# A change to a kernel

A Trainium2 kernel in raw Bass. Each change is traced through the code before it is run; then its result is given, and at the end why.

## The inputs

From the reference program:

~~~python
kernel_name = 'mk_gnn_resnorm_d1_gnn_r8_23a17b'
~~~

The reference program's inputs, by name, type and shape:

~~~text
x: float32 [12500, 160]
src: int32 [400000]
dst: int32 [400000]
edge_attr_4: float32 [400000, 4]
edge_attr_64: float32 [400000, 64]
node_vec1: float32 [12500, 1]
L0_gnn_lin1_ws: float32 [64, 64]
L0_gnn_lin1_wv: float32 [32, 32]
L0_gnn_fc_w1: float32 [64, 64]
L0_gnn_fc_w2: float32 [64, 224]
L0_gnn_sc_ws: float32 [64, 96]
L0_gnn_sc_wv: float32 [32, 32]
L0_gnn_lin2_ws: float32 [96, 96]
L0_gnn_lin2_wv: float32 [128, 32]
~~~

## The kernel

This version passes the check below. Parts that the changes do not touch are left out, as marked.

~~~python
from contextlib import ExitStack
import numpy as np
import concourse.bass as bass
from concourse import mybir
F32 = mybir.dt.float32
I32 = mybir.dt.int32
ALU = mybir.AluOpType
ACT = mybir.ActivationFunctionType
AX = mybir.AxisListType
ds = bass.ds
P = 128
N, E = 12500, 400000
S, V, HID = 64, 32, 64
F = S + 3 * V
SO = S + V
WN = 2 * S + 3 * V
PW = 14 * V
K4 = 4
AW = F
TW = AW - P
EPS = 1e-5
TILES = 3128
EP = TILES * P
QT = 4
QUADS = TILES // QT
W = 32
W8 = 8
CHECKS = 15
RING = 8
ROUNDS = QUADS // RING
REST = QUADS - ROUNDS * RING
GROUP = 2
PRING = 4
# ... lines 34 to 43 left out
NBLK = (N + P - 1) // P
REAL = -(-E // P)
LAST_REAL = REAL - (QUADS - 1) * QT
EARLY_QUAD = QUADS - 2
SPARE_FREE = QUADS - REST + 2
assert 0 < LAST_REAL <= QT and REST == 6 and ROUNDS == NBLK - 1
LASTN = N - (NBLK - 1) * P
CB = 4
SLOTS = 8
# ... lines 53 to 59 left out
HIGH = V * (PICK[2][0] + 5 * PICK[2][1] - 1)
assert LOW_STEP >= AW and HIGH >= V * (PICK[3][0] + 5 * PICK[3][1])
CHUNKS = K4 * F // P
CHUNKED = NBLK // CB * CB
XW = F + 1
HCHUNKS = NBLK // CB
# ... lines 66 to 75 left out
C_S = C_W * SO ** -0.5
# ... lines 77 to 108 left out
def setup_block(nc, io, m):
    with ExitStack() as ctx:
        def sb(name, shape, dt=F32):
            return ctx.enter_context(nc.sbuf_tensor(name, shape, dt))
        def sem(name):
            return ctx.enter_context(nc.semaphore(name))
# ... lines 115 to 117 left out
        assert at_left + 2 * QUADS <= (TILES - E4_FIRST) * K4
# ... lines 119 to 140 left out
        l2s = sb("l2s", [P, 3, SO])
# ... lines 142 to 145 left out
        stage_s = sb("stage_s", [S, S])
        stage_sc = sb("stage_sc", [S, SO])
        tbase = sb("tbase", [P, TILES], I32)
        qbase = sb("qbase", [P, QUADS], I32)
        qfirst = sb("qfirst", [P, QUADS], I32)
        delta = later[:, at_left:at_left + QUADS - 1]
        after = later[:, at_left + QUADS:at_left + 2 * QUADS - 2]
        ext = sb("ext", [P, 14])
        iotr = sb("iotr", [P, ROUNDS - 1], I32)
        fence = sb("fence", [P, ROUNDS - 1])
        bad = sb("bad", [P, CHECKS])
        badn = sb("badn", [1, 1])
        psl = [ctx.enter_context(nc.psum_tensor(f"psl{i}", [P, 512], F32)) for i in range(2)]
# ... lines 159 to 193 left out
        rest = N - HCHUNKS * CB * P
        done = CB * HCHUNKS
        block = ctx.enter_context(nc.Block())
        loads = [(stage_sc[:], io["sc_ws"])]
        for i in range(K4):
            r = slice(V * i, V * i + V)
            loads += [(l2s[r, :, :], io["lin2_ws"].rearrange("(q r) d -> r q d", r=V)),
                      (l2v[r, :, :], io["lin2_wv"].rearrange("(q r) d -> r q d", r=V))]
        for i in range(3):
            loads.append((scv[V * i:V * i + V, :], io["sc_wv"]))
        late = []
        for half in range(2):
            r = slice(S * half, S * half + S)
            at = 0
            for src, width in W_ORDER:
                late.append((m.fc2[r, 256 * half + at:256 * half + at + width], io["fc_w2"][:, src:src + width]))
                at += width
            late.append((m.fc1[r, r], io["fc_w1"]))
        n_w, n_fcw = 16 * len(loads), 16 * len(late)
        @block.sync
        def _(sp):
            sp.dma_start(stage_s[:], io["lin1_ws"]).then_inc(s_lin1, 16)
            for i in range(K4):
                sp.dma_start(l1v[V * i:V * i + V, :], io["lin1_wv"]).then_inc(s_lin1, 16)
            def load_x(c, width):
# ... lines 219 to 221 left out
                sp.dma_start(xa[:, c % SLOTS, 0:width], io["xaT"][:, c * CB * P:c * CB * P + width]).then_inc(s_xin[c % SLOTS], 16)
                sp.dma_start(xz[:, c % SLOTS, :], io["xzT"][:, c * P:c * P + P]).then_inc(s_xin[c % SLOTS], 16)
            def load_dst(half):
                tiles = slice(TILES // 2 * half, TILES // 2 * half + TILES // 2)
                sp.dma_start(m.dst[:, tiles], io["dstT"][:, tiles]).then_inc(s_dst[half], 16)
                sp.dma_start(tbase[:, tiles], io["tile_base"][:, tiles].to_broadcast([P, TILES // 2])).then_inc(s_dst[half], 16)
            load_x(0, CB * P)
            sp.dma_start(a_rows[:], io["aP"]).then_inc(s_a, 16)
            sp.dma_start(m.a[:], io["aT"]).then_inc(s_a, 16)
            for c in range(1, HCHUNKS):
# ... lines 232 to 236 left out
                if c == 9:
                    for j in range(QT):
                        sp.dma_start(qbase[W * j:W * j + W, :], io["quad_base"][j:j + 1, :].to_broadcast([W, QUADS])).then_inc(s_bases, 16)
                    sp.dma_start(qfirst[:], io["quad_base"][0:1, :].to_broadcast([P, QUADS])).then_inc(s_bases, 16)
            load_x(HCHUNKS, rest)
            sp.dma_start(m.e4[:, 0:E4_FIRST, :], io["e4T"][:, 0:E4_FIRST, :]).then_inc(s_edge, 16)
            sp.wait_ge(s_fc, 1)
            sp.sem_inc(s_tick, 1)
            for dst, src in late:
                sp.dma_start(dst, src).then_inc(s_fcw, 16)
# ... lines 247 to 250 left out
        def _(pool):
# ... lines 252 to 256 left out
            nc.gpsimd.iota(iotr[:], pattern=[[P, ROUNDS - 1]], base=P, channel_multiplier=0).then_inc(s_iota, 1)
            nc.gpsimd.iota(m.spare[:], pattern=[[1, 1]], base=SPARE, channel_multiplier=1).then_inc(s_iota, 1)
            for dst, src in loads:
                pool.dma_start(dst, src).then_inc(s_w, 16)
            pool.wait_ge(s_src, 16)
            for t in range(AHEAD * QT):
                nc.gpsimd.indirect_dma_start(
                    out=xg[:, t, :], out_offset=None, in_=io["xg"],
                    in_offset=bass.IndirectOffsetOnAxis(ap=m.src[:, t:t + 1], axis=0)).then_inc(s_xrow[t // QT], 16)
# ... lines 266 to 269 left out
        def _(dve):
            step = [0]
            def then(ins):
                ins.then_inc(s_dve, 1)
# ... lines 274 to 280 left out
            nc.vector.tensor_scalar(lw1[0:S, 0:S], stage_s[:], S ** -0.5, None, ALU.mult)
            for i in range(2, K4):
                r = slice(V * i, V * i + V)
                nc.vector.tensor_scalar(lw1[r, r], l1v[r, :], V ** -0.5, None, ALU.mult)
            for i in range(K4):
                r = slice(V * i, V * i + V)
                last = nc.vector.tensor_scalar(lw1z[r, r], l1v[r, :], V ** -0.5, None, ALU.mult)
            last.then_inc(s_lw, 1)
            def high_part(n, kind, c):
# ... lines 290 to 300 left out
                if blocks == CB:
                    nc.vector.tensor_scalar(out[:, CB - 1, 0:P], psr[n % 3][:, P:2 * P], scale[:, CB - 1, :], None, ALU.mult)
                nc.vector.tensor_tensor(out[:, :, P:F], psr[n % 3][:, 0:V * blocks].rearrange("p (b c) -> p b c", c=V),
                                        scale.to_broadcast([P, blocks, V]), ALU.mult).then_inc(s_highcp, 1)
            def identity():
                dve.wait_ge(s_iota, 7)
                then(nc.vector.tensor_copy(iotf[:], iot[:]))
                nc.vector.tensor_scalar(m.ident[:], iotf[:], 0.0, None, ALU.is_equal).then_inc(s_ident, 1)
                nc.vector.tensor_scalar(m.earlier[:], iotf[:], 0.0, None, ALU.is_lt)
                nc.vector.tensor_copy(m.win[:], iotw[:])
                nc.vector.tensor_copy(rowp[:], iotp[:]).then_inc(s_row, 1)
            def clear():
# ... lines 313 to 318 stand in the diff
                then(nc.vector.tensor_copy(place[:, 0:2], psp))
                nc.vector.tensor_scalar(dist[:], m.win[:], place[:, 0:1], None, ALU.subtract)
                then(nc.vector.tensor_copy(far[:], iotk[:]))
                then(nc.vector.tensor_scalar(far[:], far[:], place[:, 1:2], 1e6, ALU.not_equal, ALU.mult))
                then(nc.vector.tensor_tensor(m.shift[:], dist[:].unsqueeze(1).to_broadcast([P, K4, W]),
                                             far[:].unsqueeze(2).to_broadcast([P, K4, W]), ALU.add))
                nc.vector.tensor_scalar(m.ahalf[:], m.a[:], 0.5, None, ALU.mult)
            def axis(t, r, i):
# ... lines 327 to 333 stand in the diff
            def lin2_weights(k):
                for n, (part, to, scale) in enumerate(lin2_rows()):
                    if n // 5 != k:
                        continue
                    r, chunk = slice(V * (n % 4), V * (n % 4) + V), m.w5[:, n // 4, :]
                    if to is None:
                        nc.vector.tensor_scalar(chunk[r, 0:SO], l2s[r, part, :], scale, None, ALU.mult)
                    else:
                        nc.vector.tensor_scalar(axis(chunk[:, SO:2 * SO], r, to), l2v[r, part, :], scale, None, ALU.mult)
            def quarter(k):
                return slice(TILES // 4 * k, TILES // 4 * k + TILES // 4)
# ... lines 345 to 352 left out
            def earlier_starts():
                nc.vector.memset(m.off[:, 1, 0:1], -1e6)
                nc.vector.tensor_tensor(m.off[:, 1, 1:QUADS], qbase[:, 0:QUADS - 1], qfirst[:, 1:QUADS], ALU.subtract)
            def window_steps():
                nc.vector.tensor_tensor(delta, qfirst[:, 1:QUADS], qfirst[:, 0:QUADS - 1], ALU.subtract)
                nc.vector.tensor_tensor(fence[:], tbase[:, (2 * RING + 1) * QT:TILES:RING * QT], iotr[:], ALU.subtract)
            def quad_reach():
                then(nc.vector.tensor_tensor(after, qbase[:, 0:QUADS - 2], qfirst[:, 2:QUADS], ALU.subtract))
# ... lines 361 to 436 left out
        def _(pe):
            pe.wait_ge(s_ones, 1)
            def keep_warm(columns):
                nc.tensor.matmul(psf[:, 0:columns], ones[:], wide[:, 0:columns], start=True, stop=True)
            for n in range(6):
                keep_warm(512)
# ... lines 443 to 446 left out
            def last_axis(n, blocks, last):
                r = slice(0, V * blocks)
                return nc.tensor.matmul(psr[n % 3][:, r], last[r, :], lw1z[r, r], start=True, stop=True)
            def turn(j):
                pe.wait_ge(s_xrow[j], 16 * QT)
                for t in range(QT):
                    nc.tensor.matmul(pxt[:, P * t:P * t + P], xg[:, QT * j + t, 0:P], m.ident[:], start=True, stop=True,
                                     is_transpose=True, skip_group_check=True)
                pe.wait_ge(s_xlast, j + 1)
                nc.tensor.matmul(pxz[:, 0:P], xlast[:], m.ident[:], start=True, stop=True,
                                 is_transpose=True, skip_group_check=True).then_inc(s_xps, 1)
            for n, (kind, c) in enumerate(UNITS):
# ... lines 459 to 462 left out
                if kind == "h":
                    if n < WARM_UNITS:
                        keep_warm(256)
                    pe.wait_ge(s_xin[c % SLOTS], 32 * (c // SLOTS + 1))
                    left, last = xa[:, c % SLOTS, :], xz[:, c % SLOTS, :]
                else:
                    pe.wait_ge(s_xcp, c + 1)
                    pe.wait_ge(s_xzcp, c + 1)
                    left, last = xt[:], xzt[:]
# ... lines 472 to 474 left out
                for b in range(min(blocks, CB - 1)):
                    ins = rows_of(n, b, LASTN if blocks == 2 and b == 1 else P, left)
                ins.then_inc(s_low, 1)
# ... lines 478 to 481 left out
                last_axis(n, blocks, last).then_inc(s_high, 1)
                if n == 2:
                    pe.wait_ge(s_row, 1)
                    for k in range(2):
                        ins = nc.tensor.matmul(psp[:, k:k + 1], rowp[:, k, :], ones[0:1, 0:1], start=True, stop=True)
                    ins.then_inc(s_place, 1)
# ... lines 488 to 491 left out
        def _(act):
            act.dma_start(m.src[:, 0:SRC_FIRST], io["srcT"][:, 0:SRC_FIRST]).then_inc(s_src, 16)
            act.dma_start(m.es[:], io["esP"][:, 0:2 * CH]).then_inc(m.es_loaded, 16)
# ... lines 495 to 497 left out
            def low_half(n, kind, c):
# ... lines 499 to 502 left out
                for b in range(2 if (kind, c) == ("h", HCHUNKS) else CB - 1):
                    width = LASTN if (kind, c) == ("h", HCHUNKS) and b == 1 else P
                    r = slice(0, width)
# ... lines 506 to 510 left out
                    ins = nc.scalar.activation(out, psl[n % 2][r, P * b:P * b + P], ACT.Copy, scale=scale)
                ins.then_inc(s_lowcp, 1)
            def store(c):
# ... lines 514 to 520 left out
                else:
                    act.dma_start(m.h[done * P:done * P + P, :], hrow[:, c % SLOTS, 0, :]).then_inc(s_hout[c % SLOTS], 16)
                    act.dma_start(m.h[done * P + P:N, :], hrow[0:LASTN, c % SLOTS, 1, :]).then_inc(s_hout[c % SLOTS], 16)
            for n, (kind, c) in enumerate(UNITS):
                if x_unit(n + 1):
                    act.wait_ge(s_xps, UNITS[n + 1][1] + 1)
                    nc.scalar.activation(xt[:], pxt[:], ACT.Copy).then_inc(s_xcp, 1)
# ... lines 528 to 532 left out
def edge_block(nc, io, m):
    with ExitStack() as ctx:
        def sb(name, shape, dt=F32):
            return ctx.enter_context(nc.sbuf_tensor(name, shape, dt))
        def sem(name):
            return ctx.enter_context(nc.semaphore(name))
# ... lines 539 to 543 left out
        tsum = sb("tsum", [P, 2, 512])
        shifts = sb("shifts", [P, PRING, 2, K4, W])
        aggsb = sb("aggsb", [P, 2, AW])
        ag = sb("nag", [P, K4 * AW])
        xin = sb("nxin", [P, F + 2 * P])
        turned = sb("turned", [P, CHUNKS, P])
        act_s = sb("act_s", [P, S])
# ... lines 551 to 558 left out
        before = sb("before", [P, P])
# ... lines 560 to 564 left out
        psw = [ctx.enter_context(nc.psum_tensor(f"psw{b}", [P, QT, 256], F32)) for b in range(2)]
        psx = ctx.enter_context(nc.psum_tensor("psx", [P, 2 * CH], F32))
        pst = ctx.enter_context(nc.psum_tensor("pst_e", [P, 512], F32))
        psd = ctx.enter_context(nc.psum_tensor("psd", [P, 512], F32))
        psg = ctx.enter_context(nc.psum_tensor("psg", [P, 512], F32))
# ... lines 570 to 581 left out
        rows_loaded = [sem(f"rows_loaded{p}") for p in range(PLACES)]
        pad_cleared = sem("pad_cleared")
        hot_ready = sem("hot_ready")
        prod_ready = sem("prod_ready")
        shifts_ready = sem("shifts_ready")
        tiles_summed = sem("tiles_summed")
        tsum_copied = sem("tsum_copied")
        quad_summed = sem("quad_summed")
# ... lines 590 to 595 stand in the diff
        n_gate = sem("n_gate")
        n_mul = sem("n_mul")
        n_res = sem("n_res")
        n_stats = sem("n_stats")
        n_aggr = sem("n_aggr")
        n_var = sem("n_var")
        n_std = sem("n_std")
        n_rstd = sem("n_rstd")
# ... lines 604 to 623 left out
        def weigh(out, w, vec, blocks, frm, axes, n):
# ... lines 625 to 631 left out
            ev = vec[:, :, S + V * axes.start:S + V * axes.stop].rearrange("p t (i c) -> p t i c", c=V)
            return nc.vector.tensor_tensor(out, w_part, ev, ALU.mult)
        def all_products(out, w, vec, n):
            weigh(out, w, vec, (B5X, B5Y, B5Z), S, range(0, 3), n)
            weigh(out, w, vec, (B4X, B4Y), S + V, range(0, 2), n)
            weigh(out, w, vec, (B4Z,), S + V, range(2, 3), n)
            weigh(out, w, vec, (B3X, B3X + 1, B3X + 2), S + 2 * V, range(0, 3), n)
            w2 = out[:, :, V * B2A:V * B2A + 2 * S].rearrange("p t (b s c) -> p t b s c", s=2, c=V)[:, :, :, 0, :]
            halves = "p t (b c) -> p t b c"
            nc.vector.tensor_tensor(w2, w[:, :, 0:S].rearrange(halves, c=V), vec[:, :, 0:S].rearrange(halves, c=V), ALU.mult)
            return nc.vector.tensor_tensor(out[:, :, V * B1A:V * B1A + S], w[:, :, S + 3 * V:WN], vec[:, :, 0:S], ALU.mult)
        def work_bufs(o, y, yn, small, small2):
            o.y, o.yn = y, yn
            o.act_s, o.vec_s = small[:, 0:S], small[:, S:S + 3 * V]
# ... lines 646 to 648 left out
        def input_bufs(o, sums, inputs, turned_sums):
            o.ag, o.xin, o.turned = sums, inputs, turned_sums
            o.xr, o.xs, o.xv = inputs[:, 0:F], inputs[0:S, F:F + P], inputs[0:3 * V, F + P:F + 2 * P]
            return o
        def psum_bufs(o, four, last, lin):
            o.four, o.last, o.lin = four, last, lin
            return o
        main = psum_bufs(input_bufs(Shared(), ag[:], xin[:], turned[:]), psx[:], psx[:, 0:P], psx[:, 0:2 * SO])
        main.y, main.yn, main.act_s, main.vec_s = y, yn[:], act_s[:], vec_s[:]
        main.tanh_g, main.gate, main.stats, main.aggr, main.rstd = tanh_g[:], gate, stats[:], aggr[:], rstd[:]
        late = psum_bufs(input_bufs(Shared(), ag[:], xin[:], turned[:]), psx[:], psx[:, 0:P], psx[:, 0:2 * SO])
        work_bufs(late, gsum[:, 0:F], gsum[:, F:2 * F], gsum[:, 2 * F:3 * F], gsum[:, 3 * F:4 * F])
        def spare_bufs(v):
            def slots(x, z):
                return rows[:, 16 * v + x:16 * v + z, :].rearrange("p k f -> p (k f)")
            at, work = 16 * v + (8 if v else 4), 16 * v + (4 if v else 7)
            o = input_bufs(Shared(), slots(0, K4), slots(at - 16 * v, at - 16 * v + 3)[:, 0:F + 2 * P],
# ... lines 666 to 671 stand in the diff
        def _(sp):
            miss = sp.value_load(m.misses[0:1, 0:1], min_val=0, max_val=CHECKS * P)
# ... lines 674 to 688 stand in the diff
                sp.dma_start(io["out"][ds(k * P, width), :], bufs.yn[0:width, :]).then_inc(n_out, 16)
            def round_of(R, quads, loading, storing):
                if loading:
                    sp.wait_ge(agg_stored[0], 16 * ((RING // 2) * R + 1))
                    sp.sem_inc(loads_seen, 1)
                    node_load(R - 2, P, main, 0, storing)
# ... lines 695 to 702 stand in the diff
                if storing and quads == RING:
                    node_store(R - 3, P, main)
            def load_sources():
                sp.dma_start(m.src[:, SRC_FIRST:TILES], io["srcT"][:, SRC_FIRST:TILES]).then_inc(src_loaded, 16)
            with sp.If(miss == 0):
                load_sources()
                round_of(2, RING, True, False)
                with sp.Fori(3, ROUNDS) as R:
                    round_of(R, RING, True, True)
                round_of(ROUNDS, REST, True, True)
                for b in range(2):
                    sp.wait_ge(agg_stored[b], 16 * (QUADS // 2))
                sp.sem_inc(loads_seen, 1)
                node_sums(NBLK - 1, LASTN, spare[1], 2)
                node_store(ROUNDS - 3, P, main)
                node_store(ROUNDS - 2, P, late)
                node_store(NBLK - 2, P, spare[0])
                node_store(NBLK - 1, LASTN, spare[1])
                sp.wait_ge(n_out, 16 * NBLK)
            with sp.Else():
                load_sources()
                sp.wait_ge(g_zero, 1)
                with sp.Fori(0, AGG_ROWS // P) as b:
                    sp.dma_start(m.agg[ds(b * P, P), :], gsum[:]).then_inc(g_cleared, 16)
                sp.wait_ge(g_cleared, 16 * (AGG_ROWS // P))
                def tile(q, u, first):
# ... lines 729 to 731 left out
                    h = S * (u % 2)
                    sp.dma_start(es[0:S, 0:P], io["esP"][h:h + S, ds(q * CH + P * (u // 2), P)]).then_inc(g_es, 16)
                    sp.dma_start(dstrow[:], io["dst"][ds(QT * q + u, 1), :].to_broadcast([P, P])).then_inc(g_dst, 16)
                for u in range(QT):
                    tile(0, u, u == 0)
                with sp.Fori(1, QUADS) as q:
# ... lines 738 to 745 left out
                node_load(NBLK - 1, LASTN, main, 0, True)
                node_store(NBLK - 1, LASTN, main)
                sp.wait_ge(n_out, 16 * NBLK)
        @block.gpsimd
        def _(pool):
# ... lines 751 to 754 left out
            def gather(q, j, summed):
# ... lines 756 to 761 left out
                nc.gpsimd.indirect_dma_start(
                    out=rows[:, p * QT + j, :], out_offset=None, in_=m.h,
                    in_offset=bass.IndirectOffsetOnAxis(ap=m.src[:, t:t + 1], axis=0)).then_inc(rows_loaded[p], 16)
# ... lines 765 to 770 left out
            with pool.If(miss == 0):
                for q in range(AHEAD, QUADS):
                    for j in range(QT if q < QUADS - 1 else LAST_REAL):
# ... lines 774 to 787 left out
        def _(act):
            miss = act.value_load(m.misses[0:1, 0:1], min_val=0, max_val=CHECKS * P)
            def load(r):
                act.dma_start(es[:], io["esP"][:, ds(r * (2 * CH), 2 * CH)]).then_inc(es_loaded, 16)
            def load_edges(q):
# ... lines 793 to 796 left out
                tiles = slice(E4_FIRST + q * E4_PIECE, E4_FIRST + (q + 1) * E4_PIECE)
                act.dma_start(m.e4[:, tiles, :], io["e4T"][:, tiles, :]).then_inc(e4_loaded, 16)
# ... lines 799 to 805 left out
            def copy_out(q, i, b, free):
# ... lines 807 to 809 left out
                for k in range(K4):
                    r = slice(W * k, W * k + W)
                    ins = nc.scalar.activation(aggsb[r, b, :], joined(psg[r, :], k), ACT.Copy)
                ins.then_inc(agg_copied, 1)
            bases = [act.alloc_register(f"base{u}") for u in range(RING)]
            def load_bases(R, quads):
                act.load(bases[0:quads], m.base[0:1, ds(R * RING, quads)])
            def store(q, i, b, u, free):
                at = act.snap(bases[u], min_val=0, max_val=N - 1)
                act.wait_ge(agg_copied, q + 1)
# ... lines 820 to 825 left out
                act.dma_start(m.agg[ds(at, W), :].rearrange("n (k c) -> k n c", k=K4),
                              aggsb[:, b, :]).then_inc(agg_stored[b], 16)
            def copy_tiles(q, b):
                act.wait_ge(tiles_summed, q + 1)
                nc.scalar.activation(tsum[:, b, 0:PW], pst[:, 0:PW], ACT.Copy).then_inc(tsum_copied, 1)
            def node_copy(k, width, bufs):
                act.wait_ge(n_turned, 2 * k + 1)
                src = bufs.four.rearrange("p (c n) -> p c n", c=4)[:, :, 0:width]
                nc.scalar.activation(bufs.turned[:, 0:4, 0:width], src, ACT.Copy).then_inc(n_freed, 1)
# ... lines 835 to 840 stand in the diff
                act.sem_inc(n_tick, 1)
                nc.scalar.activation(bufs.act_s[r, :], bufs.lin[r, 0:S], ACT.Silu, scale=m.a[r, col])
                nc.scalar.activation(bufs.tanh_g[r, :], bufs.lin[r, S:SO], ACT.Tanh, scale=m.ahalf[r, col])
                nc.scalar.activation(bufs.vec_s[r, :], bufs.lin[r, SO:2 * SO], ACT.Copy, scale=m.a[r, col]).then_inc(n_freed, 1)
            def node_std(k, width, bufs):
                act.wait_ge(n_var, k + 1)
                nc.scalar.activation(bufs.rstd[0:width, :], bufs.rstd[0:width, :], ACT.Sqrt).then_inc(n_std, 1)
            def round_of(R, quads, first, turning, gating, edges=False):
                rest = quads < RING
                for u in range(quads):
                    i, b = R * (RING // 2) + u // 2, u % 2
                    if b == 0 and not (rest and u == quads - 2):
                        activate(i + 1, True, not (rest and u == quads - 4))
                    if gating and u == 1:
                        node_gates(R - 3, P, main)
                    if turning and u == (3 if rest else 5):
                        node_copy(R - 2, P, main)
                    if turning and u == (4 if rest else 7):
                        node_copy_last(R - 2, P, main)
                    if u or not first:
                        copy_out(R * RING + u - 1, i - 1 + b, 1 - b, not first or u >= 3)
# ... lines 862 to 869 stand in the diff
                        load_edges(u)
                    if gating and u == 6:
                        node_std(R - 3, P, main)
            with act.If(miss == 0):
                activate(0, False, True)
                round_of(0, RING, True, False, False)
                round_of(1, RING, False, False, False, True)
                round_of(2, RING, False, True, False)
                for R in range(3, ROUNDS):
                    round_of(R, RING, False, True, True)
# ... lines 880 to 890 stand in the diff
                node_std(NBLK - 2, P, spare[0])
                node_std(NBLK - 1, LASTN, spare[1])
            with act.Else():
                for q in range(E4_PIECES):
                    load_edges(q)
                with act.Fori(0, TILES) as t:
                    act.wait_ge(g_hid, t + 1)
                    nc.scalar.activation(hid[0:S, 0:P], psx[0:S, 0:P], ACT.Silu,
                                         scale=HID ** -0.5).then_inc(g_act, 1)
                    act.wait_ge(g_sum, t + 1)
                    for h, bank in enumerate((pst, psd)):
                        ins = nc.scalar.activation(gsum[:, 2 * AW * h:2 * AW * h + 2 * AW], bank[:, 0:2 * AW], ACT.Copy)
                    ins.then_inc(g_copy, 1)
                def node_all(k, width):
                    node_copy(k, width, main)
                    node_copy_last(k, width, main)
                    node_gates(k, width, main)
# ... lines 908 to 910 left out
                node_all(NBLK - 1, LASTN)
        @block.vector
        def _(dve):
            miss = dve.value_load(m.misses[0:1, 0:1], min_val=0, max_val=CHECKS * P)
            def window_hits(I, u):
                tiles = ds((I * RING + u) * QT, 2 * QT)
# ... lines 917 to 919 left out
            def products(I, u, tiles=QT):
# ... lines 921 to 928 left out
                nc.vector.tensor_tensor(
                    sel[:, q % PRING, :, :, :], hot[:, u // 2 % 2, QT * b:QT * b + QT, :].unsqueeze(2).to_broadcast([P, QT, K4, W8]),
                    m.e4[:, ds(q * QT, QT), :].unsqueeze(3).to_broadcast([P, QT, K4, W8]), ALU.mult)
# ... lines 932 to 942 left out
                nc.vector.tensor_tensor(
                    shifts[:, q % PRING, :, :, :].rearrange("p h k n -> p h (k n)"),
                    shift.unsqueeze(1).to_broadcast([P, 2, P]),
                    m.off[:, :, ds(q, 1)].to_broadcast([P, 2, P]),
                    ALU.is_equal).then_inc(shifts_ready, 1)
            def node_residual(k, width, bufs, following):
                r = slice(0, width)
                vec = bufs.y[r, S:F].rearrange("p (d i) -> p d i", i=3)
                dve.wait_ge(n_freed, 3 * k + 3)
                if following:
                    dve.wait_ge(n_norm, k)
                nc.vector.tensor_scalar(bufs.gate[r, :], bufs.tanh_g[r, :], 0.5, 0.5, ALU.mult, ALU.add).then_inc(n_gate, 1)
                nc.vector.tensor_tensor(bufs.y[r, 0:S], bufs.act_s[r, :], bufs.xr[r, 0:S], ALU.add)
                dve.wait_ge(n_gate, k + 1)
                nc.vector.tensor_tensor(vec, bufs.vec_s[r, :].rearrange("p (d i) -> p d i", i=3),
                                        bufs.gate[r, :].unsqueeze(2).to_broadcast([width, V, 3]), ALU.mult).then_inc(n_mul, 1)
                dve.wait_ge(n_mul, k + 1)
                nc.vector.tensor_tensor(bufs.y[r, S:F], bufs.y[r, S:F], bufs.xr[r, S:F], ALU.add).then_inc(n_res, 1)
# ... lines 961 to 971 left out
            def node_normalise(k, width, bufs, stored):
                r = slice(0, width)
# ... lines 974 to 979 left out
                nc.vector.tensor_scalar(bufs.yn[r, :], bufs.y[r, :], bufs.aggr[r, 0:1], bufs.rstd[r, :], ALU.subtract, ALU.mult).then_inc(n_norm, 1)
# ... lines 981 to 988 left out
            def round_of(R, quads, first, finishing, stored):
                for u in range(quads):
                    products(R, u, LAST_REAL if quads < RING and u == quads - 1 else QT)
                    if finishing and u == 2:
                        node_residual(R - 3, P, main, stored)
                    if finishing and u == 3:
                        node_stats(R - 3, P, main)
                    if finishing and u == 4:
                        node_moments(R - 3, P, main)
                    if finishing and u == 5:
                        node_variance(R - 3, P, main)
                    if finishing and u == 7:
                        node_normalise(R - 3, P, main, stored)
            with dve.If(miss == 0):
# ... lines 1003 to 1013 left out
                for I in range(E4_ROUNDS, ROUNDS):
                    round_of(I, RING, False, True, True)
                round_of(ROUNDS, REST, False, True, True)
                node_finish(ROUNDS - 2, P, late, False)
                node_finish(NBLK - 2, P, spare[0], False)
                node_finish(NBLK - 1, LASTN, spare[1], False)
                node_normalise(ROUNDS - 3, P, main, True)
                node_normalise(ROUNDS - 2, P, late, False)
                node_normalise(NBLK - 2, P, spare[0], False)
                node_normalise(NBLK - 1, LASTN, spare[1], False)
            with dve.Else():
# ... lines 1025 to 1028 left out
                with dve.Fori(0, TILES) as t:
                    step = [0]
                    def then(ins):
                        ins.then_inc(g_step, 1)
# ... lines 1033 to 1036 left out
                    nc.vector.tensor_tensor(same[:], dstrow[:], m.dst[:, ds(t, 1)].to_broadcast([P, P]), ALU.is_equal).then_inc(g_step, 1)
                    step[0] += 1
                    nc.vector.tensor_copy(idx[:, 0:1], m.src[:, ds(t, 1)]).then_inc(g_idx, 1)
                    dve.wait_ge(g_step, t * STEPS + step[0])
                    then(nc.vector.tensor_tensor(before[:], same[:], m.earlier[:], ALU.mult))
                    then(nc.vector.tensor_reduce(nbefore[:, 0:1], before[:], AX.X, ALU.max))
                    then(nc.vector.tensor_tensor(rowf[:, 0:1], m.spare[:], m.dst[:, ds(t, 1)], ALU.subtract))
                    then(nc.vector.tensor_tensor(rowf[:, 1:2], rowf[:, 0:1], nbefore[:, 0:1], ALU.mult))
                    then(nc.vector.tensor_tensor(row[:], rowf[:, 1:2], m.dst[:, ds(t, 1)], ALU.add))
                    for k in range(K4):
                        nc.vector.tensor_tensor(gsel[:, k, :], same[:], m.e4[:, ds(t, 1), k].to_broadcast([P, P]), ALU.mult)
# ... lines 1048 to 1054 left out
                node_all(NBLK - 1, LASTN, True)
        @block.tensor
        def _(pe):
# ... lines 1058 to 1061 left out
            def weights(r, b):
                if b == 0:
                    pe.wait_ge(hid_ready, r + 1)
                for c in range(2):
                    at = CH * b + P * c
                    ins = nc.tensor.matmul(psw[b][:, 2 * c:2 * c + 2, 0:WN], hid[:, at:at + P],
                                           m.fc2[:].rearrange("p (t w) -> p t w", t=2)[:, :, 0:WN], start=True, stop=True)
                ins.then_inc(w_ready, 1)
            def sum_tiles(q):
                pe.wait_ge(prod_ready, q + 1)
                for j in range(QT):
                    ins = nc.tensor.matmul(pst[W * j:W * j + W, 0:PW], sel[:, q % PRING, j, :, :], prod[:, q % PRING, j, :],
                                           start=True, stop=True, tile_position=(0, W * j))
                ins.then_inc(tiles_summed, 1)
            def combine(q, b, before):
                pe.wait_ge(tsum_copied, q + 1)
                pe.wait_ge(shifts_ready, q + 1)
                for h in range(1 + before):
                    sums = tsum[:, b ^ h, :]
                    low = sums[:, LOW_AT:LOW_AT + 2 * LOW_STEP].rearrange("p (s c) -> p s c", s=2)[:, :, 0:AW]
                    nc.tensor.matmul(psg[0:2 * W, 0:2 * AW].rearrange("p (s c) -> p s c", s=2), shifts[:, q % PRING, h, 0:2, :], low,
                                     start=(h == 0), stop=(h == before), tile_position=(0, 0))
                    ins = nc.tensor.matmul(psg[2 * W:P, 0:HIGH], shifts[:, q % PRING, h, 2:K4, :], sums[:, 0:HIGH],
                                           start=(h == 0), stop=(h == before), tile_position=(0, 2 * W))
                ins.then_inc(quad_summed, 1)
            def node_turn(k, width, bufs, c, landed):
                pe.wait_ge(n_in[c], landed)
                eye = m.ident[0:width, 0:width]
                for n in range(4):
                    ins = nc.tensor.matmul(bufs.four[:, P * n:P * n + width], bufs.ag[0:width, P * n:P * n + P], eye, start=True,
                                           stop=True, is_transpose=True, skip_group_check=True)
                ins.then_inc(n_turned, 1)
            def node_turn_last(k, width, bufs):
                pe.wait_ge(n_freed, 3 * k + 1)
                nc.tensor.matmul(bufs.last[:, 0:width], bufs.ag[0:width, 4 * P:5 * P], m.ident[0:width, 0:width], start=True,
                                 stop=True, is_transpose=True, skip_group_check=True).then_inc(n_turned, 1)
            def node_lin(k, width, bufs):
# ... lines 1099 to 1111 stand in the diff
                    q, i, b = R * RING + u, R * (RING // 2) + u // 2, u % 2
                    if not (rest and u == quads - 1):
                        weights(i + b, 1 - b)
                    if b == 0 and not (rest and u == quads - 2):
                        if gating and u in (0, 2):
                            pe.wait_ge(n_freed, 3 * R - (6 if u else 7))
                        if turning and u == 6:
                            pe.wait_ge(n_freed, 3 * R - 5)
                        hidden(i + 1)
                    if gating and u == 1:
                        node_lin(R - 3, P, main)
                    if turning and u == (3 if rest else 5):
                        if rest:
                            pe.wait_ge(n_freed, 3 * R - 6)
                        node_turn(R - 2, P, main, 0, 32 * (R - 1))
                    if turning and u == (4 if rest else 7):
                        node_turn_last(R - 2, P, main)
# ... lines 1129 to 1136 stand in the diff
                round_of(0, RING, True, False, False)
                round_of(1, RING, False, False, False)
                round_of(2, RING, False, True, False)
                for R in range(3, ROUNDS):
# ... lines 1141 to 1154 stand in the diff
                        t = q * QT + u
                        pe.wait_ge(g_es, 16 * (t + 1))
                        nc.tensor.matmul(psx[:, 0:P], m.fc1[0:S, :], es[0:S, 0:P], start=True, stop=True).then_inc(g_hid, 1)
                        pe.wait_ge(g_act, t + 1)
                        nc.tensor.matmul(psw[0][:, 0, 0:WN], hid[0:S, 0:P], m.fc2[0:S, 0:WN], start=True, stop=True).then_inc(g_w, 1)
                        pe.wait_ge(g_prod, t + 1)
                        for k in range(K4):
                            at = AW * (k % 2)
                            ins = nc.tensor.matmul((pst, psd)[k // 2][:, at:at + AW], gsel[:, k, :], picked(prod[:, 0, 0, :], k),
                                                   start=True, stop=True, skip_group_check=True)
                        ins.then_inc(g_sum, 1)
                def node_all(k, width, following):
                    if following:
                        pe.wait_ge(n_freed, 3 * k)
                    node_turn(k, width, main, 0, 32 * (k + 1))
                    node_turn_last(k, width, main)
                    node_lin(k, width, main)
# ... lines 1172 to 1174 left out
                node_all(NBLK - 1, LASTN, True)
def build(nc, io):
    with ExitStack() as ctx:
        def sb(name, shape, dt=F32):
            return ctx.enter_context(nc.sbuf_tensor(name, shape, dt))
# ... lines 1180 to 1182 left out
        m.src = sb("src_cols", [P, TILES], I32)
# ... lines 1184 to 1186 left out
        m.base = sb("window_base", [1, QUADS], I32)
        m.off = sb("tile_offset", [P, 2, QUADS])
        m.misses = sb("misses", [1, 1], I32)
        m.a = sb("a_cols", [P, NBLK])
        m.ahalf = sb("a_half", [P, NBLK])
        m.ident = sb("ident", [P, P])
        m.earlier = sb("earlier", [P, P])
        m.win = sb("win", [P, W])
        m.shift = sb("shift", [P, K4, W])
# ... lines 1196 to 1202 stand in the diff
        m.es_loaded = ctx.enter_context(nc.semaphore("es_loaded"))
        m.rows = sb("rows", [P, PLACES * QT, F])
        m.prod = sb("prod", [P, PRING, QT, PW])
        m.h_stored = [ctx.enter_context(nc.semaphore(f"h_stored{c}")) for c in range(SLOTS)]
        m.h_stores = [16 * (len(range(c, HCHUNKS, SLOTS)) + (2 if c == HCHUNKS % SLOTS else 0)) for c in range(SLOTS)]
        setup_block(nc, io, m)
        edge_block(nc, io, m)
def kernel(x, src, dst, edge_attr_4, edge_attr_64, node_vec1, L0_gnn_lin1_ws, L0_gnn_lin1_wv, L0_gnn_fc_w1,
# ... lines 1211 to 1213 left out
    x, src, dst = np.asarray(x), np.asarray(src), np.asarray(dst)
# ... lines 1215 to 1217 left out
    src, dst = padded(src, src[-1:]), padded(dst, dst[-1:])
    e4, es = padded(e4, np.zeros_like(e4[:1])), padded(es, np.zeros_like(es[:1]))
    xT = np.concatenate([x[:, :S].T, x[:, S:].reshape(N, V, 3).transpose(2, 1, 0).reshape(3 * V, N)])
# ... lines 1221 to 1229 left out
    xN = np.zeros((NBLK, P, F + 2 * P), xT.dtype)
    xN[:, :, 0:F] = np.concatenate([x, np.zeros((NBLK * P - N, F), x.dtype)]).reshape(NBLK, P, F)
    xN[:, 0:S, F:F + P], xN[:, 0:3 * V, F + P:] = xp[:, 0:S], xp[:, S:F]
    tile_base = dst.reshape(TILES, P)[:, 0]
    arrays = {
        "xg": np.concatenate([xT.T, np.asarray(node_vec1).reshape(N, 1)], axis=1),
        "quad_base": tile_base.reshape(QUADS, QT).T,
        "xN": xN.reshape(NBLK * P, F + 2 * P), "xaT": xq[0:P], "aT": a.reshape(NBLK, P).T, "aP": strided(a[:, :whole]).reshape(CHUNKED, P).T, "xzT": xz.reshape(V, chunks, CB, P).transpose(2, 0, 1, 3).reshape(CB * V, chunks * P),
        "srcT": src.reshape(TILES, P).T, "dstT": dst.reshape(TILES, P).T, "dst": dst.reshape(TILES, P),
        "tile_base": dst.reshape(TILES, P)[:, 0:1].T,
        "e4T": e4.reshape(TILES, P, K4).transpose(1, 0, 2),
        "esP": es.reshape(QUADS, 2, 2, P, S).transpose(2, 4, 0, 1, 3).reshape(2 * S, QUADS * CH),
# ... lines 1242 to 1246 left out
    io, launch = {}, {}
    for name, a in arrays.items():
        a = np.ascontiguousarray(a)
        launch[f"in_{name}"] = a
        io[name] = nc.dram_tensor(f"in_{name}", a.shape, mybir.dt.from_np(a.dtype), kind="ExternalInput").ap()
    io["out"] = nc.dram_tensor("out", (N, F), F32, kind="ExternalOutput").ap()
    build(nc, io)
    return run_bass_kernel_spmd(nc, [launch], core_ids=[0]).results[0]["out"]
~~~

## The check

Each version is built for the chip and then run in the instruction-level simulator with its race detector on. The run must end, and the outputs must be finite and agree with the reference within bounds. A version can fail by a data race, a semaphore race, a deadlock, NaN or inf, wrong values, a read of memory that it has not written, or a refusal by the build. The simulator fills memory that was never written with NaN and refuses most reads of bytes that still belong to an earlier tile. The race detector takes semaphore waits and drains, with what follows from them, as order. Queue order serves between TensorE's matmuls and transposes, except in the row-tile case below; on another engine it does not order a compute instruction's write after an earlier compute instruction's read, whatever the distance. It also counts as data races, when nothing orders them, two engines on one PSUM bank and 32-partition quadrant, reads included; two matmuls from different row tiles of one tiling mode into one bank and quadrant; and two Pool instructions in which different Q7 cores both read or both write the same 16 partitions, the cores being counted from each operand's start partition. A wait on an engine's compute instruction covers its earlier compute instructions. Most reads of SBUF or PSUM bytes last written under another tensor's name are refused, padding included.

## Change 1, to the kernel above

~~~diff
--- before.py
+++ after.py
@@ -313,6 +313,7 @@
                 nc.vector.memset(m.fc2[:], 0.0)
                 nc.vector.memset(m.fc1[:], 0.0).then_inc(s_fc, 1)
                 nc.vector.memset(m.w5[:], 0.0)
+                nc.vector.memset(m.mscs[:], 0.0)
                 then(nc.vector.memset(m.mscv[:], 0.0))
             def shift_pattern():
                 dve.wait_ge(s_place, 1)
@@ -327,7 +328,7 @@
                 return t[r, :].rearrange("p (d i) -> p d i", i=3)[:, :, i]
             def self_weights():
                 dve.wait_ge(s_w, n_w)
-                nc.vector.tensor_scalar(m.mscs[:], stage_sc[:], S ** -0.5, None, ALU.mult)
+                nc.vector.tensor_scalar(m.mscs[:, 0:SO], stage_sc[:], S ** -0.5, None, ALU.mult)
                 for i in range(3):
                     r = slice(V * i, V * i + V)
                     nc.vector.tensor_scalar(axis(m.mscv, r, i), scv[r, :], V ** -0.5, None, ALU.mult)
@@ -590,6 +591,7 @@
         agg_copied = sem("agg_copied")
         agg_stored = [sem(f"agg_stored{b}") for b in range(2)]
         n_in = [sem(f"n_in{c}") for c in range(3)]
+        n_x = [sem(f"n_x{v}") for v in range(2)]
         n_turned = sem("n_turned")
         n_freed = sem("n_freed")
         n_lin = sem("n_lin")
@@ -666,6 +668,7 @@
                            slots(11, 15).rearrange("p (c n) -> p c n", n=P))
             work_bufs(o, rows[:, work, :], rows[:, work + 1, :], rows[:, work + 2, :], rows[:, work + 3, :])
             bank = psw[v][:].rearrange("p t w -> p (t w)")
+            o.all = bank[:, 0:512 + P]
             return psum_bufs(o, bank[:, 0:512], bank[:, 512:512 + P], bank[:, 512 + P:512 + P + 2 * SO])
         spare = [spare_bufs(v) for v in range(2)]
         @block.sync
@@ -674,15 +677,14 @@
             def node_sums(k, width, bufs, c):
                 nodes, r = ds(k * P, width), slice(0, width)
                 sp.dma_start(bufs.ag[r, :], m.agg[nodes, :]).then_inc(n_in[c], 16)
-            def node_inputs(k, width, bufs, c):
-                nodes, r = ds(k * P, width), slice(0, width)
-                sp.dma_start(bufs.xin, io["xN"][ds(k * P, P), :]).then_inc(n_in[c], 16)
+            def node_inputs(k, width, bufs, arrived):
+                sp.dma_start(bufs.xin, io["xN"][ds(k * P, P), :]).then_inc(arrived, 16)
             def node_load(k, width, bufs, c, free):
                 if free:
                     sp.wait_ge(n_res, k)
                 sp.sem_inc(loads_seen, 1)
                 node_sums(k, width, bufs, c)
-                node_inputs(k, width, bufs, c)
+                node_inputs(k, width, bufs, n_in[c])
             def node_store(k, width, bufs):
                 sp.wait_ge(n_norm, k + 1)
                 sp.sem_inc(loads_seen, 1)
@@ -695,8 +697,8 @@
                 if quads < RING:
                     sp.wait_ge(prod_ready, SPARE_FREE)
                     sp.sem_inc(loads_seen, 1)
-                    node_inputs(NBLK - 2, P, spare[0], 1)
-                    node_inputs(NBLK - 1, LASTN, spare[1], 2)
+                    node_inputs(NBLK - 2, P, spare[0], n_x[0])
+                    node_inputs(NBLK - 1, LASTN, spare[1], n_x[1])
                     sp.wait_ge(agg_stored[1], 16 * (EARLY_QUAD // 2))
                     sp.sem_inc(loads_seen, 1)
                     node_sums(NBLK - 2, P, spare[0], 1)
@@ -835,6 +837,11 @@
             def node_copy_last(k, width, bufs):
                 act.wait_ge(n_turned, 2 * k + 2)
                 nc.scalar.activation(bufs.turned[:, 4, 0:width], bufs.last[:, 0:width], ACT.Copy).then_inc(n_freed, 1)
+            def spare_copy(v, k, width):
+                bufs = spare[v]
+                act.wait_ge(n_turned, 2 * k + 2)
+                src = bufs.all.rearrange("p (c n) -> p c n", c=CHUNKS)[:, :, 0:width]
+                nc.scalar.activation(bufs.turned[:, :, 0:width], src, ACT.Copy).then_inc(n_freed, 2)
             def node_gates(k, width, bufs):
                 r, col = slice(0, width), ds(k, 1)
                 act.wait_ge(n_lin, k + 1)
@@ -862,8 +869,6 @@
                     copy_tiles(R * RING + u, b)
                     if u or not first:
                         store(R * RING + u - 1, i - 1 + b, 1 - b, (u - 1) % RING, not first or u >= 3)
-                    if rest and u == 5:
-                        node_gates(R - 2, P, late)
                     if u == 0:
                         load_bases(R, quads)
                     if edges:
@@ -880,11 +885,10 @@
                 round_of(ROUNDS, REST, False, True, True)
                 copy_out(QUADS - 1, QUADS // 2 - 1, 1, True)
                 store(QUADS - 1, QUADS // 2 - 1, 1, REST - 1, True)
-                node_copy(NBLK - 2, P, spare[0])
-                node_copy_last(NBLK - 2, P, spare[0])
+                node_gates(ROUNDS - 2, P, late)
+                spare_copy(0, NBLK - 2, P)
                 node_gates(NBLK - 2, P, spare[0])
-                node_copy(NBLK - 1, LASTN, spare[1])
-                node_copy_last(NBLK - 1, LASTN, spare[1])
+                spare_copy(1, NBLK - 1, LASTN)
                 node_gates(NBLK - 1, LASTN, spare[1])
                 node_std(ROUNDS - 3, P, main)
                 node_std(ROUNDS - 2, P, late)
@@ -1099,13 +1103,32 @@
                 pe.wait_ge(n_freed, 3 * k + 2)
                 both, outs, outv = (bufs.lin[0:width, x:y] for x, y in ((0, 2 * SO), (0, SO), (SO, 2 * SO)))
                 steps = [(both, bufs.turned[:, n, 0:width], m.w5[:, n, :]) for n in range(CHUNKS)]
-                steps += [(outs, bufs.xs[:, 0:width], m.mscs[:]), (outv, bufs.xv[:, 0:width], m.mscv[:])]
+                steps += [(outs, bufs.xs[:, 0:width], m.mscs[:, 0:SO]), (outv, bufs.xv[:, 0:width], m.mscv[:])]
                 for n, (out, left, right) in enumerate(steps):
                     ins = nc.tensor.matmul(out, left, right, start=(n == 0), stop=(n == len(steps) - 1), skip_group_check=True)
                 ins.then_inc(n_lin, 1)
-            def keep_warm(times):
-                for n in range(times):
-                    nc.tensor.matmul(pst[:, 0:256], m.ident[:], tsum[:, 0, 0:256], start=True, stop=True)
+            def spare_inputs(v, width):
+                bufs = spare[v]
+                pe.wait_ge(n_x[v], 16)
+                nc.tensor.matmul(bufs.lin[0:width, :], bufs.xs[:, 0:width], m.mscs[:], start=True, stop=False, skip_group_check=True)
+                nc.tensor.matmul(bufs.lin[0:width, SO:2 * SO], bufs.xv[:, 0:width], m.mscv[:], start=False, stop=False,
+                                 skip_group_check=True)
+            def spare_turn(v, k, width):
+                bufs = spare[v]
+                pe.wait_ge(n_in[1 + v], 16)
+                eye = m.ident[0:width, 0:width]
+                for n in range(CHUNKS):
+                    out = bufs.four[:, P * n:P * n + width] if n < 4 else bufs.last[:, 0:width]
+                    ins = nc.tensor.matmul(out, bufs.ag[0:width, P * n:P * n + P], eye, start=True, stop=True, is_transpose=True,
+                                           skip_group_check=True)
+                ins.then_inc(n_turned, 2)
+            def spare_sums(v, k, width):
+                bufs = spare[v]
+                pe.wait_ge(n_freed, 3 * k + 2)
+                for n in range(CHUNKS):
+                    ins = nc.tensor.matmul(bufs.lin[0:width, :], bufs.turned[:, n, 0:width], m.w5[:, n, :], start=False,
+                                           stop=(n == CHUNKS - 1), skip_group_check=True)
+                ins.then_inc(n_lin, 1)
             def round_of(R, quads, first, turning, gating):
                 rest = quads < RING
                 for u in range(quads):
@@ -1129,8 +1152,6 @@
                     if u or not first:
                         combine(q - 1, 1 - b, not first or u >= 2)
                     sum_tiles(q)
-                    if rest and u == 5:
-                        node_lin(R - 2, P, late)
             with pe.If(miss == 0):
                 hidden(0)
                 weights(0, 0)
@@ -1141,14 +1162,13 @@
                     round_of(R, RING, False, True, True)
                 round_of(ROUNDS, REST, False, True, True)
                 combine(QUADS - 1, 1, True)
-                keep_warm(6)
-                node_turn(NBLK - 2, P, spare[0], 1, 32)
-                node_turn_last(NBLK - 2, P, spare[0])
-                node_lin(NBLK - 2, P, spare[0])
-                keep_warm(2)
-                node_turn(NBLK - 1, LASTN, spare[1], 2, 32)
-                node_turn_last(NBLK - 1, LASTN, spare[1])
-                node_lin(NBLK - 1, LASTN, spare[1])
+                node_lin(ROUNDS - 2, P, late)
+                spare_turn(0, NBLK - 2, P)
+                spare_inputs(0, P)
+                spare_sums(0, NBLK - 2, P)
+                spare_turn(1, NBLK - 1, LASTN)
+                spare_inputs(1, LASTN)
+                spare_sums(1, NBLK - 1, LASTN)
             with pe.Else():
                 with pe.Fori(0, QUADS) as q:
                     for u in range(QT):
@@ -1196,7 +1216,7 @@
         m.spare = sb("spare", [P, 1], I32)
         m.fc1 = sb("fc1", [P, P])
         m.fc2 = sb("fc2", [P, 2 * 256])
-        m.mscs = sb("mscs", [S, SO])
+        m.mscs = sb("mscs", [S, 2 * SO])
         m.mscv = sb("mscv", [3 * V, 3 * V])
         m.w5 = sb("w5", [P, CHUNKS, 2 * SO])
         m.es = sb("es", [P, 2 * CH])
~~~

### Trace

1. The hunks, in order.
 - `clear`: adds `memset(m.mscs[:], 0.0)` on DVE.
 - `self_weights`: writes only `m.mscs[:, 0:SO]`.
 - Semaphores: adds `n_x[0..1]`.
 - `spare_bufs`: adds `o.all = bank[:, 0:512 + P]`, a view of `psw[v]`.
 - SP: `node_inputs` takes its semaphore as an argument; the spare inputs count on `n_x[v]` instead of `n_in[1]` and `n_in[2]`.
 - ACT: adds `spare_copy`, which reads `bufs.all`, writes `turned` and adds 2 to `n_freed`. `node_gates` for `late` moves from u == 5 to after the last `store`.
 - PE: `node_lin` takes `m.mscs[:, 0:SO]`; `keep_warm` goes; `spare_inputs`, `spare_turn` and `spare_sums` come. `node_lin` for `late` moves behind `combine(QUADS - 1, ...)`.
 - `build`: `mscs` grows from [64, 96] to [64, 192].

2. Sizes. S = 64, V = 32, so F = 160, SO = 96 and CHUNKS = 4*160/128 = 5. QUADS = 3128/4 = 782, ROUNDS = 97, REST = 6, NBLK = 98. The growth of `mscs` is 384 bytes per partition, which is small. The new right operand `m.mscs[:]` is 192 wide and matches `bufs.lin`, which is `bank[:, 640:832]`.

3. `mscs`: are all 192 columns written under that name before PE reads them? The memset writes the whole tensor. The scaled copy then overwrites columns 0:96, leaving zeros in 96:192. The memset is followed by `then(nc.vector.memset(m.mscv[:], 0.0))`, whose increment covers the earlier memset. The body of `then` and its waits are partly left out, but `mscv` already needs the same order between its memset and the `axis` writes. With the zeros, `spare_inputs` opens all of `lin` with `start=True`, and the second matmul adds `xv` into columns 96:192. The arithmetic matches the old order of sums.

4. Counts on `n_in` and `n_x`. `node_inputs(..., n_x[0])` gives 16 and PE waits 16. `node_sums(NBLK - 2, P, spare[0], 1)` gives `n_in[1]` 16, and `node_sums(NBLK - 1, LASTN, spare[1], 2)` gives `n_in[2]` 16. `spare_turn` waits `n_in[1 + v]` for 16. Each semaphore has one DMA, so no partial counts mix. Main blocks still put both DMAs on `n_in[0]`, 32 per block. `node_residual` reads `xr` for the spares after `n_freed`, which follows `n_lin`, which follows the PE wait on `n_x`; that read stays ordered.

5. Counts on `n_turned` and `n_freed`. Spare 0 has k = 96. Before it, `n_turned` is 192; `spare_turn` adds 2, making 194 = 2*96 + 2, which `spare_copy` awaits. `n_freed` before it is 3*96 = 288, after `node_gates(95)`. The copy adds 2, making 290 = 3k + 2, for `spare_sums`. `node_gates` adds one, making 291. Spare 1 continues at 196, 293 and 294. These engine increments of 2 are a form whose legality no printed line contradicts; the Trainium skill gives 1 for compute semaphores as the usual amount, so a little doubt remains.

6. Does moving the `late` work produce a cycle? On PE the order is `combine(781)`, `node_lin(95)`, `spare_turn(0)`. On ACT it is `copy_out(781)`, `store`, `node_gates(95)`, `spare_copy(0)`. `node_lin(95)` needs `n_freed` at 287, given by `node_copy` and `node_copy_last` at u == 3 and 4 of the rest round. `node_gates(95)` then needs `n_lin` at 96, which that `node_lin` gives. PE never waits on a later ACT item. SP's sums for spare 1 wait on the stores, which precede `node_gates(95)`. No cycle appears.

7. Is `psw[0]` free when `spare_turn(0)` writes it? Quad 780 used bank pair 0 and quad 781 pair 1. `combine(QUADS - 1, ...)` waits `tsum_copied` at 782, which follows `sum_tiles(781)`, which waits `prod_ready` at 782. DVE's products have therefore finished reading both pairs. `psx` for `late` is likewise untouched by `hidden` after u == 2 in the rest round, since u == 4 is skipped. This closes.

8. PSUM layout of a spare. `psw[v]` is [P, 4, 256] fp32, 4096 bytes per partition, or two banks. `four` is columns 0:512, the first bank. `last` is 512:640 and `lin` is 640:832, both in the second bank (512:1024). `o.all` covers 0:640, thus the first bank and the first 128 columns of the second.

9. Accumulation bits. The fifth transpose goes to `last`, then `spare_inputs` uses `start=True` in the same bank. The Trainium skill (PSUM page) says `first_mm` clears bits, not data, over the bank and the quadrants written. The transposed data in `last` survives. The bits of columns 640:832 are then set by the `mscs` matmul, and nothing starts again in that bank before `spare_sums`, whose matmuls add. The numbers would hold.

10. Who else touches the second bank meanwhile? PE runs
 `ins.then_inc(n_turned, 2)` at the end of `spare_turn(0)`, then `spare_inputs(0, P)`, whose only wait is `pe.wait_ge(n_x[v], 16)`.
 ACT runs `act.wait_ge(n_turned, 2 * k + 2)` and then an activation whose `src` is `bufs.all.rearrange(...)`, all five chunks.
 Question: does anything order the two matmuls of `spare_inputs` against that activation?
 - PE to ACT: the increment sits on the fifth transpose, issued before `spare_inputs`, so ACT's wait does not cover the later matmuls.
 - ACT to PE: the copy's `then_inc(n_freed, 2)` is awaited only by `pe.wait_ge(n_freed, 3 * k + 2)` in `spare_sums`, after `spare_inputs`.
 - `n_x[0]` comes from an SP DMA issued once `prod_ready` reaches `SPARE_FREE`, and does not depend on the copy.
 Nothing else lies between. The matmuls write columns 640:832 and ACT reads 512:640, on the same partitions and quadrants of one bank.

11. Do disjoint columns excuse this? The Trainium skill (PSUM page) says a different address in the same bank and quadrant still collides, with TensorE writes against ScalarE reads included. The check counts that pair as a data race. The previous code had `node_lin` wait for both copies through `n_freed` at 3k + 2 before its first write to `lin`, so this exposure is new. The suspicion stands.

12. Spare 1 has the same shape: `spare_inputs(1, LASTN)` against `spare_copy(1, ...)` in the second bank of `psw[1]`, with quadrants shared for the rows the matmul writes. LASTN = 12500 - 97*128 = 84, so quadrants 0 to 2 meet.

13. The copy itself: source [P, 5, width] crosses two banks in one read, which the Trainium skill (advanced details) allows on trn2. The destination `slots(11, 15)` has 4*160 = 640 = 5*128 columns, so the shapes agree.

14. Weighing. Counts, values and progress hold; the increment of 2 is a minor doubt over the build. The unordered PE write and ACT read in one bank exists on every schedule of the `miss == 0` path, with no semaphore chain either way. The forecast is a data race, a PSUM bank conflict between `spare_inputs` and `spare_copy`.

Verdict before the run: it fails with a data race (chance of passing: 5 in 100).

### Result

The version failed with a data race.

~~~text
PsumBankConflict: PSUM bank conflict (core 0): Activation READ(psw0) and the earlier PE WRITE(psw0) both use PSUM bank 1, partitions 0-31, and nothing orders them: the earlier instruction is PE instruction #9586 and engine Activation is only synchronized with PE instructions through #9584.
Prior Instruction I-54470 :  PE Matmult out=[dt.float32@psw0_set+736:[[1024, 128], [1, 96]]] in=[dt.float32@mscv_set:[[96, 96], [1, 96]], dt.float32@rows_set+928:[[10240, 96], [1, 128]]] start_tensor_calc=False stop_tensor_calc=False tile_size=(128, 128) tile_position=(0, 0) 
Current Instruction I-28800 : ACT Activation out=[dt.float32@rows_set+1760:[[10240, 128], [1, 640]]] in=[dt.float32@psw0_set:[[1024, 128], [1, 640]], 0, 1, 0] func=ActivationFunctionType.Copy  update:S[n_freed]+=2
~~~

## Trying a fix

Steps 10 and 12 found this. PE #9584 is the fifth transpose, carrying `n_turned`; #9586 is the `mscv` matmul at `psw0` column 736, against the `spare_copy` read of columns 0:640. The increment must sit behind both input matmuls, for both spares, which keeps the merged copy.

~~~diff
--- before.py
+++ after.py
@@ -1113,5 +1113,5 @@
                 nc.tensor.matmul(bufs.lin[0:width, :], bufs.xs[:, 0:width], m.mscs[:], start=True, stop=False, skip_group_check=True)
                 nc.tensor.matmul(bufs.lin[0:width, SO:2 * SO], bufs.xv[:, 0:width], m.mscv[:], start=False, stop=False,
-                                 skip_group_check=True)
+                                 skip_group_check=True).then_inc(n_turned, 2)
             def spare_turn(v, k, width):
                 bufs = spare[v]
@@ -1120,7 +1120,6 @@
                 for n in range(CHUNKS):
                     out = bufs.four[:, P * n:P * n + width] if n < 4 else bufs.last[:, 0:width]
-                    ins = nc.tensor.matmul(out, bufs.ag[0:width, P * n:P * n + P], eye, start=True, stop=True, is_transpose=True,
-                                           skip_group_check=True)
-                ins.then_inc(n_turned, 2)
+                    nc.tensor.matmul(out, bufs.ag[0:width, P * n:P * n + P], eye, start=True, stop=True, is_transpose=True,
+                                     skip_group_check=True)
             def spare_sums(v, k, width):
                 bufs = spare[v]
~~~

The wait of `spare_copy` at 2k + 2 now covers five transposes and both input matmuls, and `spare_sums` still waits for the copy before writing `lin`. Totals stay 194 and 196. The start flags keep their order, so the sums still accumulate. The copy now also depends on `n_x[v]`, whose DMA waits on nothing behind the copy, so no cycle arises. A hidden fault in the moved `late` work or a left-out line is the remaining risk. Chance of passing: 88 in 100.

The patched version passed the check.

The run confirms that the moved increment orders both input matmuls before `spare_copy`, for both spares; the patched version was not run on a chip. The patch cures the fault. It gives up the overlap of `spare_inputs` with the copy, which now also waits for `n_x[v]`. The try says that the increment "must sit behind both input matmuls"; that is stronger than the rule, which asks for an order in either direction. Awaiting `n_freed` at `3 * k + 2` before `spare_inputs` would order the copy before the matmuls and keep the merged copy as well. The two hunks were not tested apart.

## Why change 1 failed

The deciding rule comes from the PSUM page of the Trainium skill and from the check: a TensorE write and a ScalarE read of one bank and quadrant need an order, even on disjoint columns. Before the change, `node_lin` waited for both copies before its first write to `lin`. A run on a chip could go wrong too: the page reports PSUM_COLLISION and wrong data when such accesses overlap. No chip run is shown here.

The trace in hindsight. One sentence proves to be false: step 3's "The arithmetic matches the old order of sums." The old `node_lin` added `xs` and `xv` after the five chunks, while `spare_inputs` now puts them first; the terms are the same, the order is not, and the forecast did not rest on it. Step 10 decided the case, and step 11 supplied the rule for disjoint columns.

Step 5's doubt about increments of 2 is settled for the build and simulator: the message itself shows `S[n_freed]+=2`, and the patched version passes with that increment and with the one of `n_turned`. Step 3 leaned on the left-out body of `then`, and step 7 on the left-out place of the `prod_ready` increment.

Step 12 named the same fault for spare 1 in `psw[1]`; the report shows only `psw0`. The patched version mends both, because both spares go through the same two functions.

To carry over. When matmuls are moved ahead of a wait so that they run beside a PSUM evacuation, compare bank and quadrant of the write and the read, not columns. A semaphore increment on an earlier matmul does not cover the ones issued after it.
